# Experts phase: the down projection as a three-product F32R split with per-tile split of the down weights, a re-staggered tile pipeline on all engines, and scratch buffers moved onto reused SBUF

A Trainium2 kernel in raw Bass, reviewed for correctness before it was run.

## The reference

~~~python
import numpy as np
import jax
import jax.numpy as jnp
def _softmax(x, axis=-1):
    return jax.nn.softmax(x, axis=axis)
def _gelu(x):
    return jax.nn.gelu(x, approximate=True)
def _silu(x):
    return jax.nn.silu(x)
def _sigmoid(x):
    return jax.nn.sigmoid(x)
def _layernorm(x, axis=-1, eps=1e-05):
    m = jnp.mean(x, axis=axis, keepdims=True)
    v = jnp.var(x, axis=axis, keepdims=True)
    return (x - m) / jnp.sqrt(v + eps)
def _scatter_add(tgt, idx, src, axis=0):
    return tgt.at[idx].add(src)
def _segment_sum(src, seg, n):
    return jax.ops.segment_sum(src, seg, n)
kernel_name = 'mk_prb_d1_jaxref_r4_f7dfc9'
def setup_inputs(seed: int=0):
    np.random.seed(seed)
    _w = jnp.asarray
    def _L0_attn_setup():
        import jax, jax.numpy as jnp
        import numpy as np
        B, S, D, H = (2, 512, 512, 16)
        HD = D // H
        def _alibi_slopes(num_heads):
            ratio = 2.0 ** (-8.0 / num_heads)
            return ratio ** jnp.arange(1, num_heads + 1, dtype=jnp.float32)
        key = jax.random.key(seed)
        ks = jax.random.split(key, 9)
        sd = 1.0 / np.sqrt(D)
        inp = {'x': jax.random.normal(ks[0], (B, S, D), dtype=jnp.float32)}
        for i, name in enumerate(['Wq', 'Wk', 'Wv', 'Wo']):
            inp[name] = jax.random.normal(ks[1 + i], (D, D), dtype=jnp.float32) * sd
        for i, name in enumerate(['bq', 'bk', 'bv', 'bo']):
            inp[name] = jax.random.normal(ks[5 + i], (D,), dtype=jnp.float32) * 0.02
        return inp
    _L0_attn_in = _L0_attn_setup()
    def _L0_ffn_setup():
        import jax, jax.numpy as jnp
        import numpy as np
        E = 8
        TOP_K = 2
        D = 512
        F_E = 2048 // E
        EPS = 1e-06
        SCALE = E / TOP_K
        key = jax.random.key(seed)
        ks = jax.random.split(key, 6)
        B, S = (2, 512)
        std = 0.02
        return {'hidden_states': jax.random.normal(ks[0], (B, S, D), jnp.float32), 'router_w': jax.random.normal(ks[1], (E, D), jnp.float32) * std, 'norm_w': jnp.ones((D,), jnp.float32), 'gate_w': jax.random.normal(ks[2], (E, D, F_E), jnp.float32) * std, 'up_w': jax.random.normal(ks[3], (E, D, F_E), jnp.float32) * std, 'down_w': jax.random.normal(ks[4], (E, F_E, D), jnp.float32) * std}
    _L0_ffn_in = _L0_ffn_setup()
    _d = {'L0_attn_x': _L0_attn_in['x'], 'L0_attn_Wq': _L0_attn_in['Wq'], 'L0_attn_bq': _L0_attn_in['bq'], 'L0_attn_Wk': _L0_attn_in['Wk'], 'L0_attn_bk': _L0_attn_in['bk'], 'L0_attn_Wv': _L0_attn_in['Wv'], 'L0_attn_bv': _L0_attn_in['bv'], 'L0_attn_Wo': _L0_attn_in['Wo'], 'L0_attn_bo': _L0_attn_in['bo'], 'L0_ffn_router_w': _L0_ffn_in['router_w'], 'L0_ffn_norm_w': _L0_ffn_in['norm_w'], 'L0_ffn_gate_w': _L0_ffn_in['gate_w'], 'L0_ffn_up_w': _L0_ffn_in['up_w'], 'L0_ffn_down_w': _L0_ffn_in['down_w']}
    _x0 = _d['L0_attn_x']
    _d['L0_attn_x'] = jax.random.normal(jax.random.fold_in(jax.random.key(seed), 1), (2, 2048, 512), dtype=_x0.dtype)
    del _x0
    return _d
def reference(L0_attn_x, L0_attn_Wq, L0_attn_bq, L0_attn_Wk, L0_attn_bk, L0_attn_Wv, L0_attn_bv, L0_attn_Wo, L0_attn_bo, L0_ffn_router_w, L0_ffn_norm_w, L0_ffn_gate_w, L0_ffn_up_w, L0_ffn_down_w):
    def _L0_attn_ref(x, Wq, bq, Wk, bk, Wv, bv, Wo, bo):
        import jax, jax.numpy as jnp
        import numpy as np
        B, S, D, H = (2, 512, 512, 16)
        HD = D // H
        def _alibi_slopes(num_heads):
            ratio = 2.0 ** (-8.0 / num_heads)
            return ratio ** jnp.arange(1, num_heads + 1, dtype=jnp.float32)
        b, s, d = x.shape
        def proj(W, bias):
            return (x @ W + bias).reshape(b, s, H, HD).transpose(0, 2, 1, 3)
        q, k, v = (proj(Wq, bq), proj(Wk, bk), proj(Wv, bv))
        scores = jnp.einsum('bhqd,bhkd->bhqk', q, k) / jnp.sqrt(jnp.float32(HD))
        distances = jnp.arange(1 - s, 1, dtype=jnp.float32)
        bias = _alibi_slopes(H)[None, :, None, None] * distances[None, None, None, :]
        scores = scores + bias
        causal = jnp.tril(jnp.ones((s, s), dtype=bool))[None, None]
        scores = jnp.where(causal, scores, jnp.finfo(scores.dtype).min)
        attn = jax.nn.softmax(scores, axis=-1)
        ctx = jnp.einsum('bhqk,bhkd->bhqd', attn, v)
        ctx = ctx.transpose(0, 2, 1, 3).reshape(b, s, d)
        return ctx @ Wo + bo
    def _L0_ffn_ref(hidden_states, router_w, norm_w, gate_w, up_w, down_w):
        import jax, jax.numpy as jnp
        import numpy as np
        E = 8
        TOP_K = 2
        D = 512
        F_E = 2048 // E
        EPS = 1e-06
        SCALE = E / TOP_K
        B, S, Dm = hidden_states.shape
        T = B * S
        flat = hidden_states.reshape(T, Dm)
        xf = flat.astype(jnp.float32)
        var = jnp.mean(xf * xf, axis=-1, keepdims=True)
        router_in = norm_w * (xf * jax.lax.rsqrt(var + EPS)).astype(flat.dtype)
        logits = router_in @ router_w.T
        probs = jax.nn.softmax(logits, axis=-1)
        topw, topi = jax.lax.top_k(probs, TOP_K)
        topw = topw / jnp.sum(topw, axis=-1, keepdims=True)
        cw = jnp.zeros((T, E), flat.dtype).at[jnp.arange(T)[:, None], topi].add(topw)
        g = jnp.einsum('td,edf->tef', flat, gate_w)
        u = jnp.einsum('td,edf->tef', flat, up_w)
        a = jax.nn.silu(g) * u
        expert_out = jnp.einsum('tef,efd->ted', a, down_w)
        y = jnp.einsum('ted,te->td', expert_out, cw) * SCALE
        return y.reshape(B, S, Dm)
    x = L0_attn_x
    xn = _layernorm(x, axis=-1)
    x = x + _L0_attn_ref(xn, L0_attn_Wq, L0_attn_bq, L0_attn_Wk, L0_attn_bk, L0_attn_Wv, L0_attn_bv, L0_attn_Wo, L0_attn_bo) + _L0_ffn_ref(xn, L0_ffn_router_w, L0_ffn_norm_w, L0_ffn_gate_w, L0_ffn_up_w, L0_ffn_down_w)
    return x
_drawn_inputs = setup_inputs
def setup_inputs(seed=0):
    import zlib
    import numpy as np
    out = dict(_drawn_inputs(seed))
    spreads = {'L0_ffn_norm_w': (1.0, 0.2)}
    factors = {'L0_attn_bq': 8.0, 'L0_attn_bk': 8.0, 'L0_attn_bv': 3.213, 'L0_attn_bo': 3.144}
    for name, (base, spread) in spreads.items():
        noise = np.random.default_rng([zlib.crc32(name.encode()), seed]).standard_normal(out[name].shape)
        drawn = base * np.exp(spread * noise) if base else spread * noise
        out[name] = jnp.asarray(drawn.astype(out[name].dtype))
    for name, factor in factors.items():
        out[name] = (out[name] * factor).astype(out[name].dtype)
    return out
~~~

## The kernel before

This version passed the check below.

Parts that the change does not touch are left out, as marked.

~~~python
import collections
import itertools
from contextlib import ExitStack
import concourse.bass as bass
from concourse import mybir
F32 = mybir.dt.float32
F32R = mybir.dt.float32r
BF16 = mybir.dt.bfloat16
I32 = mybir.dt.int32
U32 = mybir.dt.uint32
ACT = mybir.ActivationFunctionType
ALU = mybir.AluOpType
AX = mybir.AxisListType
P = 128
B, S, D, H = 2, 2048, 512, 16
HD = D // H
E, TOP_K = 8, 2
F = 2048 // E
T = B * S
TT = T // P
QT = S // P
KD = D // P
KF = F // P
CH = 512
TPC = CH // P
NCH = T // CH
G = D // P
HPG = P // HD
NH = B * H
NMT = (TOP_K * T + E * (P - 1)) // P
LN_EPS, RMS_EPS = 1e-5, 1e-6
MOE_SCALE = E / TOP_K
SCALE = float(HD) ** -0.5
NEG = -float(2 ** 100)
ROW_BIAS, ROW_MAX, ROWS = 96, 98, 100
# ... lines 36 to 48 left out
S_UNITS = score_units()
NS = len(S_UNITS)
M_WIDE = 512
M_PARTS = S // M_WIDE
M_UNITS = [(qt, part) for qt in range(QT) for part in range((qt * P) // M_WIDE + 1)]
NM = len(M_UNITS)
M_SLOTS = NM + 1
# ... lines 56 to 68 left out
LAST_UNIT = [max(u for u in range(NS) for part in S_UNITS[u] if part[0] == qc) for qc in range(S // CH)]
KIND = "PPWPPPPPPWPPPPQPPPWPPQPQPPWPPWQPPP"
ORDER = ("SMMMVVVMVMMVLSSMVMLLSMVMMVOVSLMSMVSLSMLMLVSMSMVSLMLMLVMMOVSMSSVMMSVMVMDOSLMVLLSVSMVSVMSMVSMMVSMVMSLD"
         "LVSLMLLVMDLSMVSMMSSVMSVLSVXWVSLVLLDSOVSVLLS")
BACK = {'V': 8, 'L': 4, 'O': 1}
HEADS_RING = 3
P_RING = 9
P_SLOT = [*range(8), *range(9), *range(8), *range(9)]
assert len(P_SLOT) == NS
M_BUFS, S_BUFS = 3, 3
S_BANK = [u % S_BUFS for u in range(NS - 1)] + [1]
# ... lines 80 to 90 left out
ATTEND = attend_order()
FREE_TURNS = [i for i, (kind, u, back) in enumerate(ATTEND) if kind == "M" and "O" in [a[0] for a in ATTEND[:i]]]
LOOPS = (NH - 2) // HEADS_RING
# ... lines 94 to 101 left out
PV_START = max(units_between(u) for u in range(NS))
VS = 3 * HD
UW = 2 * P
NU = T // UW
IW = H * S // P
X_RING = 4
ROWS_RING = 8
QK_RING = 4
ST_DMAS = 7
STEPS_PER_PAIR = 34
# ... lines 112 to 123 left out
class Links:
# ... lines 125 to 132 left out
    def settle(self):
        self.eng.wait_ge(self.sem, self.base + self.n)
def attention_and_experts(nc, x, Wq, bq, Wk, bk, Wv, bv, Wo, bo, rwT, nw, gate_w, up_w, down_w,
                          cst, rows, alibi, spread, token_pairs, no_pairs, no_rows, out):
    with ExitStack() as top:
        def dram(name, shape, dt):
            return nc.dram_tensor(name, shape, dt).ap()
# ... lines 140 to 148 left out
        def sb(ctx, name, shape, dt):
            return ctx.enter_context(nc.sbuf_tensor(name, shape, dt))
        def ps(ctx, name, shape, dt=F32):
            return ctx.enter_context(nc.psum_tensor(name, shape, dt))
        def sem(ctx, name):
            return ctx.enter_context(nc.semaphore(name))
# ... lines 155 to 217 left out
def project(nc, sb, ps, sem, t):
# ... lines 219 to 221 left out
    NJ = 2 * G + TPC
    BANKS = 4
    FIRST_BANKS = 3
# ... lines 225 to 228 left out
    FIRST_MAXIMA = units[:NJ], units[NJ:]
# ... lines 230 to 234 left out
    with ExitStack() as ctx:
# ... lines 236 to 305 left out
        N_SMALL = 9
# ... lines 307 to 311 left out
        def _(sp):
# ... lines 313 to 340 left out
            def load_slot(n, r):
# ... lines 342 to 348 left out
                sp.dma_start(*bias).then_inc(st_loaded[r], 16)
            def chunk(c, par, load, last=False):
                sp.wait_ge(xn_ready, TPC * (c + 1))
                sp.dma_start(t["xn_d"][bass.ds(c * CH, CH), :].rearrange("(j p) d -> p j d", p=P),
# ... lines 353 to 389 left out
        def _(pool):
            def w_low(w):
                pool.wait_ge(w_hi_done, w + 1)
                nc.gpsimd.tensor_tensor(w_lo[:, w], w_from[w][:, :, :], w_hi[w][:, :, :].bitcast(F32),
                                        ALU.subtract).then_inc(w_split, 1)
            pool.wait_ge(xn_ready, TPC)
            for w in range(3):
# ... lines 397 to 399 left out
            pool.wait_ge(al_hi_ready, 1)
            nc.gpsimd.tensor_tensor(al[:, 1], al_raw[:, :], al[:, 0].bitcast(F32), ALU.subtract).then_inc(al_ready, 1)
            for par in range(2):
                nc.gpsimd.memset(v_rows[:, par, :, :, HD:2 * HD].bitcast(F32), 1.0).then_inc(v_ones, 1)
# ... lines 404 to 410 left out
            def v_low(c, par, j):
                pool.wait_ge(v_high_ready, TPC * c + j + 1)
                nc.gpsimd.tensor_tensor(v_rows[:, par, :, j, 2 * HD:VS], v_raw[:, j].rearrange("p (h w) -> p h w", h=H),
                                        v_rows[:, par, :, j, 0:HD].bitcast(F32), ALU.subtract).then_inc(v_low_ready, 1)
            pool.sem_inc(v_low_ready, TPC)
            with nc.gpsimd.Fori(0, NCH // 2 - 1) as i:
# ... lines 417 to 429 left out
        def _(act):
            def w_high(w):
                act.wait_ge(w_raw_loaded[w], 16)
                nc.scalar.activation(w_hi[w][:, :, :], w_from[w][:, :, :], ACT.Copy).then_inc(w_hi_done, 1)
            def deviation(c):
                act.wait_ge(ve_ready, c + 1)
# ... lines 436 to 445 left out
            def x_high(c, par, k):
                act.wait_ge(xt_ready, KD * c + k + 1)
                nc.scalar.activation(x_hi[par][:, k], xt[:, k % 2], ACT.Copy).then_inc(xh_ready, 1)
            def qk_high(c, g):
                act.wait_ge(pj_ready, NJ * c + g + 1)
# ... lines 451 to 453 left out
            def v_high(c, par, j):
# ... lines 455 to 457 left out
                nc.scalar.activation(v_rows[:, par, :, j, 0:HD], v_raw[:, j].rearrange("p (h w) -> p h w", h=H),
                                     ACT.Copy).then_inc(v_high_ready, 1)
            act.sem_inc(ssq_ready, 1)
            for p in range(QK_RING):
# ... lines 462 to 492 left out
        def _(dve):
# ... lines 494 to 500 left out
            def norm_stats(c, par):
# ... lines 502 to 508 left out
                step(last)
                nc.vector.tensor_scalar(ve[:, :], mv[:, :, 1], LN_EPS, None, ALU.add).then_inc(ve_ready, 1)
            def normalise(c, par):
                dve.wait_ge(sd_ready, c + 1)
                inverse_root(rstd[:, :], ve[:, :], sd[:, :])
                for j in range(TPC):
                    nc.vector.tensor_scalar(xs[par][:, j], xs[par][:, j], mv[:, j, 0:1], rstd[:, j:j + 1],
                                            ALU.subtract, ALU.mult).then_inc(xn_ready, 1)
            def mean_square(c):
                dve.wait_ge(ssq_ready, 1 + TPC * (c + 1))
                nc.vector.tensor_scalar(ms[:, :], ssq[:, :], 1.0 / D, RMS_EPS, ALU.mult, ALU.add).then_inc(ms_ready, 1)
            def router_scale(c, par):
                dve.wait_ge(rsd_ready, c + 1)
                inverse_root(rms[:, par], ms[:, :], rsd[:, :])
            def x_low(c, par, k):
                dve.wait_ge(xh_ready, KD * c + k + 1)
                nc.vector.tensor_tensor(x_lo[par][:, k], xt[:, k % 2], x_hi[par][:, k].bitcast(F32),
                                        ALU.subtract).then_inc(xl_ready, 1)
            def qk_low(c, g):
                dve.wait_ge(qk_hi_ready, 2 * G * c + g + 1)
                nc.vector.scalar_tensor_tensor(qk_lo[:, g % QK_RING], pj[:, g % BANKS], b_col[:, g // G, g % G:g % G + 1],
                                               qk_hi[:, g % QK_RING].bitcast(F32), ALU.add,
                                               ALU.subtract).then_inc(pj_used, 1)
            def keep_values(c, j):
                dve.wait_ge(pj_ready, NJ * c + 2 * G + j + 1)
                dve.wait_ge(v_low_ready, TPC * c + j + 1)
                if j == 0:
                    dve.wait_ge(w_split, 2)
                nc.vector.tensor_tensor(v_raw[:, j], pj[:, j % BANKS], bv_row[:, :], ALU.add).then_inc(pj_used, 1)
            def route(c, par):
                dve.wait_ge(r_ready, c + 1)
# ... lines 540 to 568 left out
            nc.vector.tensor_tensor(rw[:, :, E:2 * E], rw_raw[:, :, :], rw[:, :, 0:E].bitcast(F32),
                                    ALU.subtract).then_inc(rw_ready, 1)
            router_scale(0, 0)
            def take_maximum(m):
# ... lines 573 to 582 left out
            def maxima_rows():
# ... lines 584 to 588 left out
                nc.vector.tensor_tensor(m_rows[:, 1], mp[0:QT, 0:P], m_rows[:, 0].bitcast(F32),
                                        ALU.subtract).then_inc(m_rows_ready, 1)
            def chunk(c, par, ahead, last=False, first_maxima=None):
                def beside(g):
                    for m in first_maxima[g] if first_maxima else ():
# ... lines 594 to 629 left out
        def _(pe):
# ... lines 631 to 636 left out
            def maximum_tile(m):
# ... lines 638 to 646 left out
                nc.tensor.matmul(first_bank(m)[:, 0:w], q_st[0][0:ROW_MAX, qt * P:(qt + 1) * P],
                                 k_st[0][0:ROW_MAX, k0:k0 + w], start=True, stop=True).then_inc(m_scored, 1)
            def tile(c, g, pairs, maxima=()):
                pe.wait_ge(pj_used, NJ * c + g + 1)
# ... lines 651 to 682 left out
            for k in range(KD):
                transpose_x(0, 0, k)
            def chunk(c, par, ahead, last=False, first_maxima=((),) * NJ):
                pe.wait_ge(xl_ready, 2 + KD * (c + 1))
                pe.wait_ge(w_hi_done, 1)
# ... lines 688 to 703 left out
            pe.wait_ge(m_taken, M_SLOTS)
            nc.tensor.transpose(mp[0:QT, 0:P], m_max[:, :], ident).then_inc(m_scored, 1)
def attend(nc, sb, ps, sem, t):
    ident, pairs = t["ident"], t["pairs"]
# ... lines 708 to 711 left out
    with ExitStack() as ctx:
# ... lines 713 to 765 left out
        QCS = S // CH
# ... lines 767 to 772 left out
        def _(sp):
# ... lines 774 to 785 left out
            def store_context(n, qc):
                sp.wait_ge(o_added, 2 + QCS * n + qc + 1)
                at = slice(qc * CH, (qc + 1) * CH)
                sp.dma_start(t["ctx_d"][bass.ds(n * HD, HD), at], high_sums[0:HD, qc % 2, :]).then_inc(ctx_stored[qc % 2], 16)
                sp.dma_start(t["weight_sums_d"][bass.ds(n, 1), at], high_sums[HD:HD + 1, qc % 2, :]).then_inc(ctx_stored[qc % 2], 16)
            for p in range(2):
                sp.wait_ge(t["v_stored"][p], 16 + 16 * NCH // B // 2)
# ... lines 793 to 795 left out
            sp.wait_ge(q_ones, HEADS_RING)
            def step_n(n, r, load_ahead=True, maxima=True, before=True, after_sums=0, then=None):
                sums = 0
                if load_ahead:
# ... lines 800 to 810 left out
            def load_gate_up(e):
                for part, name in enumerate(("gate_w", "up_w")):
                    sp.dma_start(t["gu_raw"][:, bass.ds(e, 1), :, part * F:(part + 1) * F].rearrange("p a k f -> p (a k) f"),
                                 t[name][bass.ds(e, 1), :, :].rearrange("a (k p) f -> p (a k) f", p=P)).then_inc(gu_loaded, 16)
            def load_last_slot():
                sp.wait_ge(pv_done, PV_START + NS * (NH - 2))
# ... lines 817 to 856 left out
        def _(pool):
            def low_part(n, u):
                pool.wait_ge(p_ready, NS * n + u + 1)
                nc.gpsimd.tensor_tensor(*low_operands(u), ALU.subtract).then_inc(lo_ready_pool, 1)
            def step_n(n, before=True):
                for kind, u, back in ATTEND:
                    if kind == "L" and (before or not back):
# ... lines 864 to 873 left out
        def _(act):
# ... lines 875 to 877 left out
            def weights(n, u):
# ... lines 879 to 886 left out
                nc.scalar.activation(scores if KIND[u] == "Q" else probs[:, P_SLOT[u]], scores, ACT.Exp,
                                     scale=SCALE).then_inc(p_ready, 1)
            def take_sums(n, qc):
                act.wait_ge(pv_done, PV_START + NS * n + LAST_UNIT[qc] + 1)
                act.wait_ge(ctx_stored[qc % 2], 32 * (QCS // 2 * n + qc // 2 + 1))
                nc.scalar.activation(high_sums[:, qc % 2, :], o_ps[0:2 * HD, qc % 2, :], ACT.Copy).then_inc(o_copied, 1)
            def share_weights():
                act.wait_ge(gap_ready, 1)
                nc.scalar.activation(ratio[:, :], gap[:, :], ACT.Exp).then_inc(ratio_ready, 1)
            def step_n(n, before=True, share_at=None):
                for i, (kind, u, back) in enumerate(ATTEND):
                    if i == share_at:
# ... lines 899 to 909 left out
        def _(dve):
            step = Links(dve, dve_step)
            V = nc.vector
# ... lines 913 to 926 left out
            def low_part(n, u):
                dve.wait_ge(p_ready, NS * n + u + 1)
                V.tensor_tensor(probs_lo[:, P_SLOT[u]], s_ps[:, S_BANK[u]], probs_hi[:, P_SLOT[u]].bitcast(F32),
                                ALU.subtract).then_inc(lo_ready_dve, 1)
            def mask_scores(n, u):
                at = s_diagonals(u)
# ... lines 933 to 941 left out
            def maxima_rows(n):
# ... lines 943 to 945 left out
                step(V.tensor_copy(m_rows[:, 0], src))
                V.tensor_tensor(m_rows[:, 1], src, m_rows[:, 0].bitcast(F32), ALU.subtract).then_inc(m_rows_ready, 1)
            def add_sums(n, qc):
                dve.wait_ge(o_copied, QCS * n + qc + 1)
                high = high_sums[0:HD, qc % 2, :]
                V.tensor_tensor(high, o_ps[2 * HD:VS, qc % 2, :], high, ALU.add).then_inc(o_added, 1)
            numbers, firsts = t["rows_c"][:, 0:E], t["rows_c"][0:1, E:]
            shift = P.bit_length() - 1
            def place_tokens():
                top_val = t["top_val"]
                share = pairs[:, :, :, 1].bitcast(F32)
                V.tensor_tensor(gap[:, :], top_val[:, :, 1], top_val[:, :, 0], ALU.subtract).then_inc(gap_ready, 1)
                step.issue(V.tensor_copy(idx_f[:, :, :], t["top_idx"][:, :, 0:TOP_K]))
                yield
# ... lines 960 to 965 left out
                step.settle()
                V.tensor_tensor(both[:, :, :], hot[:, 0], hot[:, 1], ALU.add).then_inc(hot_ready, 1)
                yield
                yield
# ... lines 970 to 1074 left out
                V.tensor_copy(after[:, :], opens[:, :])
            def step_n(n, maxima=True, before=True, then=(), pieces=None):
                for i, (kind, u, back) in enumerate(ATTEND):
                    if back and not before:
# ... lines 1079 to 1103 left out
            def first_inverses():
# ... lines 1105 to 1108 left out
                dve.wait_ge(inv_hi_ready, 1)
                V.tensor_tensor(t["inv_lo"], t["inv"], t["inv_hi"].bitcast(F32), ALU.subtract).then_inc(inv_ready, 1)
            def split_wo():
                dve.wait_ge(spread_loaded, 16 * B)
# ... lines 1113 to 1124 left out
        def _(pe):
            def maximum_tile(n, r, m, first=False):
                qt, part = M_UNITS[m]
                k0, w = m_span(m)
# ... lines 1129 to 1132 left out
                nc.tensor.matmul(m_ps[:, m % M_BUFS, 0:w], q_st[r][0:ROW_MAX, qt * P:(qt + 1) * P],
                                 k_st[r][0:ROW_MAX, k0:k0 + w], start=True, stop=True).then_inc(m_scored, 1)
            def transpose_maxima(n):
                pe.wait_ge(m_taken, M_SLOTS * (n + 1))
                nc.tensor.transpose(m_ps[0:QT, NM % M_BUFS, 0:P], m_max[:, :], ident).then_inc(m_scored, 1)
            def score_tile(n, r, u, first=False):
                held, back = bank_before(u)
                if not (first and back):
# ... lines 1141 to 1148 left out
            def value_products(n, r, u):
                if KIND[u] == "W":
                    pe.wait_ge(p_ready, NS * n + u + 1)
                else:
                    pe.wait_ge(lo_ready_dve if KIND[u] == "Q" else lo_ready_pool, low_count(n, u))
                for qc, kt, q0, w, at in S_UNITS[u]:
                    if kt == 0:
# ... lines 1156 to 1166 left out
            def count_tokens():
# ... lines 1168 to 1170 left out
                nc.tensor.matmul(m_ps[:, 0, 0:TT * E], t["triu"], hot2, start=True, stop=True)
                nc.tensor.matmul(m_ps[:, 0, TT * E:2 * TT * E], t["ones"], hot2, start=True, stop=True).then_inc(counted, 1)
            def step_n(n, r, v_round, st_round=None, before=True):
                maxima = st_round is not None
                r1 = (r + 1) % HEADS_RING
# ... lines 1176 to 1202 left out
def output(nc, sb, ps, sem, t):
    TPU = UW // P
    KH = KD // 2
    BATCH_UNITS = NU // B
# ... lines 1207 to 1212 left out
    with ExitStack() as ctx:
# ... lines 1214 to 1243 left out
        def _(sp):
# ... lines 1245 to 1254 left out
            def load_down(e):
                sp.dma_start(w_down[:, e], t["down_w"][e].rearrange("(k p) n -> p k n", p=P)).then_inc(w_down_loaded, 16)
            load_sums(0)
            sp.dma_start(inv, inverse_rows(t["weight_sums_d"][H:NH, :])).then_inc(weight_sums_loaded, 16)
# ... lines 1259 to 1316 left out
        def _(act):
# ... lines 1318 to 1320 left out
            for u in range(NU):
                act.wait_ge(ctx_ready, u + 1)
                act.wait_ge(projected, u + 1)
                nc.scalar.activation(ctx_hi[:, u % 2], sums[:, u % 2], ACT.Copy).then_inc(hi_ready, 1)
                nc.scalar.activation(half(w_hi, u), half(w_raw, u), ACT.Copy).then_inc(w_hi_ready, 1)
        @block.vector
        def _(dve):
            V = nc.vector
            dve.sem_inc(taken, 2 * TPU)
            def context(u):
                dve.wait_ge(sums_loaded[u % 2], 16 * (u // 2 + 1))
                dve.wait_ge(inv_spread, u // 2 + 1)
                V.tensor_tensor(sums[:, u % 2], sums[:, u % 2], inv_ps[:, :, u % 2 * UW:(u % 2 + 1) * UW],
                                ALU.mult).then_inc(ctx_ready, 1)
            def context_low(u):
                dve.wait_ge(hi_ready, u + 1)
                V.tensor_tensor(ctx_lo[:, u % 2], sums[:, u % 2], ctx_hi[:, u % 2].bitcast(F32), ALU.subtract).then_inc(lo_ready, 1)
            def weights_low(u):
                dve.wait_ge(w_hi_ready, u + 1)
                V.tensor_tensor(half(w_lo, u), half(w_raw, u), half(w_hi, u).bitcast(F32), ALU.subtract)
            def take(u):
                r = u % X_RING
                dve.wait_ge(x_loaded[r], 16 * (u // X_RING + 1))
                V.tensor_tensor(xb[:, r], xb[:, r], bo_row[:, :].unsqueeze(1).to_broadcast([P, TPU, D]),
                                ALU.add).then_inc(xb_ready, 1)
                dve.wait_ge(projected, 2 + u + 1)
                dve.wait_ge(xb_ready, u + 1)
                for j in range(TPU):
                    V.tensor_tensor(xb[:, r, j], out_ps[:, u % 2, j], xb[:, r, j], ALU.add).then_inc(taken, 1)
            context(0)
            dve.wait_ge(weight_sums_loaded, 16)
# ... lines 1352 to 1355 left out
            dve.wait_ge(inv_hi_ready, 1)
            V.tensor_tensor(inv_lo, inv, inv_hi.bitcast(F32), ALU.subtract).then_inc(inv_ready, 1)
            for u in range(NU):
                if u + 1 < NU:
# ... lines 1360 to 1369 left out
                b, at = 2 * pair // BATCH_UNITS, 2 * pair % BATCH_UNITS * UW
                rows = slice(2 * H * b, 2 * H * (b + 1))
                if b:
                    pe.wait_ge(inv_loaded, 32)
                if pair:
                    pe.wait_ge(ctx_ready, 2 * pair)
                for g in range(G):
                    last = nc.tensor.matmul(inv_ps[:, g], spread[rows, g * P:(g + 1) * P], inv_st[rows, at:at + 2 * UW],
                                            start=True, stop=True)
                last.then_inc(inv_spread, 1)
            spread_inverses(0)
            for u in range(NU):
                pe.wait_ge(hi_ready, u + 1)
                pe.wait_ge(taken, TPU * (u + 1))
                for n, (lhs, w) in enumerate(((ctx_hi, wo_hi), (ctx_hi, wo_lo), (ctx_lo, wo_hi))):
                    if n == 2:
                        pe.wait_ge(lo_ready, u + 1)
                    for j in range(TPU):
                        for g in range(G):
                            last = nc.tensor.matmul(out_ps[:, u % 2, j], lhs[:, u % 2, g, j * P:(j + 1) * P], w[:, g, :],
                                                    start=(g == 0 and n == 0), stop=(g == G - 1 and n == 2))
                last.then_inc(projected, 1)
                if u % 2 == 0 and u + 2 < NU:
                    spread_inverses(u // 2 + 1)
def experts(nc, sb, ps, sem, t):
    ident, tile_expert, add_after, lists = t["ident"], t["tile_expert"], t["add_after"], t["lists"]
    w_hi, w_lo, w_down, out = t["w_hi"], t["w_lo"], t["w_down"], t["out"]
    xg, xg_loaded, rows, rows_ready = t["xg"], t["xg_loaded"], t["tile_rows"], t["rows_ready"]
    w_down_loaded, stored = t["w_down_loaded"], t["stored"]
    R = ROWS_RING
    with ExitStack() as ctx:
        sb(ctx, "w_down_place", [P, E, KF, D], F32)
        share = sb(ctx, "share", [P, 2], F32)
        x_hi, x_lo = (t["at"](name, t["k_at"] + 8 * D * a, [P, 2, KD, P], F32R) for a, name in enumerate(("ex_hi", "ex_lo")))
        y = t["at"]("y", t["q_at"], [P, 2, D], F32)
        th = sb(ctx, "th", [P, 2, F], F32)
        gated = sb(ctx, "gated", [P, 2, F], F32)
        inner = sb(ctx, "inner", [P, 2, F], F32)
        inner_t = sb(ctx, "inner_t", [P, 2, KF, P], F32)
        xt_ps = ps(ctx, "xt_ps", [P, 2, KD, P])
        h_ps = ps(ctx, "h_ps", [P, 2, 2 * F])
        it_ps = ps(ctx, "it_ps", [P, 2, CH])
        y_ps = ps(ctx, "y_ps", [P, 2, D])
        held = sem(ctx, "held")
        share_ready = sem(ctx, "share_ready")
        x_turned = sem(ctx, "x_turned")
        x_hi_ready = sem(ctx, "ex_hi_ready")
        x_lo_ready = sem(ctx, "ex_lo_ready")
        h_ready = sem(ctx, "h_ready")
        th_ready = sem(ctx, "th_ready")
        gated_ready = sem(ctx, "gated_ready")
        inner_ready = sem(ctx, "inner_ready")
        inner_turned = sem(ctx, "inner_turned")
        inner_t_ready = sem(ctx, "inner_t_ready")
        y_made = sem(ctx, "y_made")
        y_scaled = sem(ctx, "y_scaled")
        added = [sem(ctx, f"added{p}") for p in range(2)]
        block = ctx.enter_context(nc.Block())
        def over_tiles(engine, step, at=0):
            loops = (NMT - 3) // 2
            with engine.Fori(at, loops) as i:
                for p in range(2):
                    step(2 * i + p, p, NMT)
            for tile in range(2 * loops, NMT):
                step(tile, tile % 2, NMT - tile)
        @block.sync
        def _(sp):
            for e in (6, 7, 4, 5):
                if e == 4:
                    for r in (2, 3):
                        sp.wait_ge(stored[r], 16 * (NU // X_RING) + 16)
                sp.dma_start(w_down[:, e], t["down_w"][e].rearrange("(k p) n -> p k n", p=P)).then_inc(w_down_loaded, 16)
        @block.gpsimd
        def _(pool):
            def hold():
                pool.sem_inc(held, 1)
            def take_rows(n, r):
                nc.gpsimd.tensor_copy(rows[:, r % R:r % R + 1], lists[:, bass.ds(n, 1), 0]).then_inc(rows_ready, 1)
            def fetch(n, r):
                p = r % 2
                pool.wait_ge(x_turned, n + 1)
                pool.wait_ge(rows_ready, n + 1)
                hold()
                nc.gpsimd.indirect_dma_start(out=xg[p][:, :], out_offset=None, in_=t["xn_d"],
                                             in_offset=bass.IndirectOffsetOnAxis(ap=rows[:, r % R:r % R + 1], axis=0)
                                             ).then_inc(xg_loaded[p], 16)
            def take_shares(n, p):
                nc.gpsimd.tensor_copy(share[:, p:p + 1], lists[:, bass.ds(n, 1), 1].bitcast(F32)).then_inc(share_ready, 1)
            def add_rows(n, r, first):
                p = r % 2
                if not first:
                    after = pool.value_load(add_after[0:1, bass.ds(n, 1)], min_val=16, max_val=16 * (NMT // 2 + 1))
                    pool.wait_ge(added[1 - p], after)
                elif n:
                    pool.wait_ge(added[1 - p], 16)
                pool.wait_ge(y_scaled, 2 + n + 1)
                hold()
                nc.gpsimd.indirect_dma_start(out=out, out_offset=bass.IndirectOffsetOnAxis(ap=rows[:, r:r + 1], axis=0),
                                             in_=y[:, p, :], in_offset=None, compute_op=ALU.add).then_inc(added[p], 16)
            pool.sem_inc(x_turned, 2)
            take_shares(0, 0)
            for n in range(2, 4):
                fetch(n, n)
            for r in range(X_RING):
                pool.wait_ge(stored[r], 16 * (NU // X_RING) + 16)
            def step(n, r, left, first=False):
                add_rows(n, r, first)
                if left > 4:
                    fetch(n + 4, r + 4)
                if left > 1:
                    take_shares(n + 1, (r + 1) % 2)
                if left > 5:
                    take_rows(n + 5, r + 5)
            loops = (NMT - 5) // R
            for n in range(R):
                step(n, n, NMT, first=n < 3)
            with nc.gpsimd.Fori(1, loops) as i:
                for r in range(R):
                    step(R * i + r, r, NMT)
            for n in range(R * loops, NMT):
                step(n, n % R, NMT - n)
            for p in range(2):
                pool.wait_ge(added[p], 16 * len(range(p, NMT, 2)))
        @block.scalar
        def _(act):
            def high(n, p):
                act.wait_ge(x_turned, 2 + n + 1)
                act.wait_ge(h_ready, n + 1)
                nc.scalar.activation(x_hi[:, p], xt_ps[:, p], ACT.Copy).then_inc(x_hi_ready, 1)
            def half_tanh(n, p):
                act.wait_ge(h_ready, 2 + n + 1)
                act.wait_ge(inner_ready, n + 1)
                nc.scalar.activation(th[:, p], h_ps[:, p, 0:F], ACT.Tanh, scale=0.5).then_inc(th_ready, 1)
            def scale(n, p, first):
                act.wait_ge(y_made, 2 + n + 1)
                act.wait_ge(share_ready, n + 1)
                if not first:
                    act.wait_ge(added[p], 16 * (n // 2))
                nc.scalar.activation(y[:, p], y_ps[:, p], ACT.Copy, scale=share[:, p:p + 1]).then_inc(y_scaled, 1)
            act.sem_inc(y_scaled, 2)
            high(0, 0)
            high(1, 1)
            half_tanh(0, 0)
            def step(n, p, left, first=False):
                if left > 1:
                    half_tanh(n + 1, 1 - p)
                if left > 2:
                    high(n + 2, p)
                scale(n, p, first)
            for n in range(2):
                step(n, n, NMT, first=True)
            over_tiles(nc.scalar, step, at=1)
        @block.vector
        def _(dve):
            V = nc.vector
            def low(n, p):
                dve.wait_ge(x_hi_ready, n + 1)
                V.tensor_tensor(x_lo[:, p], xt_ps[:, p], x_hi[:, p].bitcast(F32), ALU.subtract).then_inc(x_lo_ready, 1)
            def gate(n, p):
                dve.wait_ge(th_ready, n + 1)
                V.scalar_tensor_tensor(gated[:, p], th[:, p], 1.0, h_ps[:, p, 0:F], ALU.add, ALU.mult).then_inc(gated_ready, 1)
                dve.wait_ge(gated_ready, n + 1)
                dve.wait_ge(inner_turned, n + 1)
                V.scalar_tensor_tensor(inner[:, p], gated[:, p], 0.5, h_ps[:, p, F:2 * F], ALU.mult, ALU.mult).then_inc(inner_ready, 1)
            def take_turned(n, p):
                dve.wait_ge(inner_turned, 2 + n + 1)
                dve.wait_ge(y_made, n + 1)
                V.tensor_copy(inner_t[:, p], it_ps[:, p, 0:F].rearrange("p (k n) -> p k n", k=KF)).then_inc(inner_t_ready, 1)
            for s in (x_lo_ready, inner_ready, inner_t_ready):
                dve.sem_inc(s, 2)
            low(0, 0)
            low(1, 1)
            gate(0, 0)
            def step(n, p, left):
                take_turned(n, p)
                if left > 1:
                    gate(n + 1, 1 - p)
                if left > 2:
                    low(n + 2, p)
            over_tiles(nc.vector, step)
        @block.tensor
        def _(pe):
            def expert_of(n):
                return pe.value_load(tile_expert[0:1, bass.ds(n, 1)], min_val=0, max_val=E - 1)
            def turn_rows(n, p):
                pe.wait_ge(xg_loaded[p], 16 * (n // 2 + 1))
                pe.wait_ge(x_lo_ready, n + 1)
                for k in range(KD):
                    last = nc.tensor.transpose(xt_ps[:, p, k], xg[p][:, k * P:(k + 1) * P], ident)
                last.then_inc(x_turned, 1)
            def gate_up(n, p, e):
                pe.wait_ge(x_lo_ready, 2 + n + 1)
                pe.wait_ge(inner_ready, n + 1)
                for k in range(KD):
                    for m, (lhs, w) in enumerate(((x_hi, w_hi), (x_hi, w_lo), (x_lo, w_hi))):
                        rhs = w[:, bass.ds(e, 1), k, :].rearrange("p a f -> p (a f)")
                        last = nc.tensor.matmul(h_ps[:, p], lhs[:, p, k], rhs, start=(k == 0 and m == 0),
                                                stop=(k == KD - 1 and m == 2))
                last.then_inc(h_ready, 1)
            def turn_inner(n, p):
                pe.wait_ge(inner_ready, 2 + n + 1)
                pe.wait_ge(inner_t_ready, n + 1)
                for k in range(KF):
                    last = nc.tensor.transpose(it_ps[:, p, k * P:(k + 1) * P], inner[:, p, k * P:(k + 1) * P], ident)
                last.then_inc(inner_turned, 1)
            def down(n, p, e):
                pe.wait_ge(w_down_loaded, 16 * E)
                pe.wait_ge(inner_t_ready, 2 + n + 1)
                pe.wait_ge(y_scaled, n + 1)
                for k in range(KF):
                    rhs = w_down[:, bass.ds(e, 1), k, :].rearrange("p a n -> p (a n)")
                    last = nc.tensor.matmul(y_ps[:, p], inner_t[:, p, k], rhs, start=(k == 0), stop=(k == KF - 1))
                last.then_inc(y_made, 1)
            for s in (h_ready, inner_turned, y_made):
                pe.sem_inc(s, 2)
            turn_rows(0, 0)
            turn_rows(1, 1)
            gate_up(0, 0, expert_of(0))
            at_hand = {}
            def step(n, p, left):
                e = at_hand.pop(p, None) if p else expert_of(n)
                if left > 1:
                    at_hand[1 - p] = expert_of(n + 1)
                turn_inner(n, p)
                if left > 1:
                    gate_up(n + 1, 1 - p, at_hand[1 - p])
                if left > 2:
                    turn_rows(n + 2, p)
                down(n, p, e)
            over_tiles(nc.tensor, step)
def kernel(**inputs):
    import numpy as np
    import concourse.bacc as bacc
    from concourse.bass_utils import run_bass_kernel_spmd
    pre = {n: np.ascontiguousarray(a) for n, a in inputs.items()}
    i, j = np.arange(P)[:, None], np.arange(P)[None, :]
    f32 = np.float32
    def columns(a):
        return np.ascontiguousarray(a.reshape(KD, P, -1).transpose(1, 0, 2).reshape(P, -1))
    arrays = {
        "x": pre["L0_attn_x"].reshape(T, D),
        "Wq": pre["L0_attn_Wq"], "bq": columns(pre["L0_attn_bq"]), "Wk": pre["L0_attn_Wk"], "bk": columns(pre["L0_attn_bk"]),
        "Wv": pre["L0_attn_Wv"], "bv": pre["L0_attn_bv"], "Wo": pre["L0_attn_Wo"], "bo": pre["L0_attn_bo"],
        "rwT": columns(pre["L0_ffn_router_w"].T), "nw": columns(pre["L0_ffn_norm_w"]),
        "gate_w": pre["L0_ffn_gate_w"], "up_w": pre["L0_ffn_up_w"], "down_w": pre["L0_ffn_down_w"],
        "cst": np.concatenate([i == j, np.where(j <= i, 0.0, NEG), np.where(j >= i, 0.0, NEG), i < j,
                               np.ones((P, P))], axis=1).astype(f32),
        "rows": np.tile(np.concatenate([np.arange(E), P * np.arange(NMT + 1)]).astype(f32), (P, 1)),
        "alibi": ((2.0 ** (-8.0 / H)) ** np.arange(1, H + 1)[:, None] * np.arange(1 - S, 1)[None, :] / SCALE).astype(f32),
        "spread": np.tile(np.arange(H)[:, None] == np.arange(D)[None, :] // HD, (2, 1)).astype(f32),
        "token_pairs": np.stack([np.repeat(i + P * np.arange(TT)[None, :], TOP_K, axis=1),
                                 np.zeros((P, TT * TOP_K))], axis=-1).reshape(P, -1).astype(np.int32),
        "no_pairs": np.stack([T + np.arange(NMT * P) // NMT, np.zeros(NMT * P)], axis=-1).reshape(P, -1).astype(np.int32),
        "no_rows": np.zeros((P, D), f32),
    }
    nc = bacc.Bacc("TRN2", target_bir_lowering=False, num_devices=1)
    args = {n: nc.dram_tensor(f"in_{n}", a.shape, mybir.dt.from_np(a.dtype), kind="ExternalInput").ap()
            for n, a in arrays.items()}
    args["out"] = nc.dram_tensor("out", (T + P, D), F32, kind="ExternalOutput").ap()
    attention_and_experts(nc, **args)
    r = run_bass_kernel_spmd(nc, [{f"in_{n}": a for n, a in arrays.items()}], core_ids=[0])
    return np.asarray(r.results[0]["out"])[:T].reshape(B, S, D)
~~~

## The change

The down projection of each expert tile stops being a plain F32 matmul. Its activations and weights are each split into a rounded high part and a remainder in F32R, and the product becomes high×high, high×low and low×high. The weights are split per tile: ScalarE writes `wd_hi`, VectorE writes `wd_lo`, both double buffered in regions that earlier phases no longer need. The pipeline is re-staggered so that `down(n - 1)` and `scale(n - 2)` run in step n, and row fetches run five tiles ahead.

~~~diff
--- before.py
+++ after.py
@@ -1399,14 +1399,17 @@
     R = ROWS_RING
     with ExitStack() as ctx:
         sb(ctx, "w_down_place", [P, E, KF, D], F32)
         share = sb(ctx, "share", [P, 2], F32)
+        wd_hi = [t["at"]("wd_hi0", t["inv_at"], [P, KF, D], F32R), t["at"]("wd_hi1", t["q_at"] + 8 * D, [P, KF, D], F32R)]
+        wd_lo = [t["at"]("wd_lo0", t["inv_at"] + 4 * KF * D, [P, KF, D], F32R), sb(ctx, "wd_lo1", [P, KF, D], F32R)]
         x_hi, x_lo = (t["at"](name, t["k_at"] + 8 * D * a, [P, 2, KD, P], F32R) for a, name in enumerate(("ex_hi", "ex_lo")))
         y = t["at"]("y", t["q_at"], [P, 2, D], F32)
-        th = sb(ctx, "th", [P, 2, F], F32)
-        gated = sb(ctx, "gated", [P, 2, F], F32)
+        th = [t["at"]("th0", t["v_at"], [P, F], F32), t["at"]("th1", t["v_at"] + 4 * (IW + 2 * D), [P, F], F32)]
+        gated = sb(ctx, "gated", [P, F], F32)
         inner = sb(ctx, "inner", [P, 2, F], F32)
-        inner_t = sb(ctx, "inner_t", [P, 2, KF, P], F32)
+        inner_hi = sb(ctx, "inner_hi", [P, 2, KF, P], F32R)
+        inner_lo = sb(ctx, "inner_lo", [P, 2, KF, P], F32R)
         xt_ps = ps(ctx, "xt_ps", [P, 2, KD, P])
         h_ps = ps(ctx, "h_ps", [P, 2, 2 * F])
         it_ps = ps(ctx, "it_ps", [P, 2, CH])
         y_ps = ps(ctx, "y_ps", [P, 2, D])
@@ -1419,13 +1422,22 @@
         th_ready = sem(ctx, "th_ready")
         gated_ready = sem(ctx, "gated_ready")
         inner_ready = sem(ctx, "inner_ready")
         inner_turned = sem(ctx, "inner_turned")
-        inner_t_ready = sem(ctx, "inner_t_ready")
+        inner_hi_ready = sem(ctx, "inner_hi_ready")
+        inner_lo_ready = sem(ctx, "inner_lo_ready")
+        wd_hi_ready = sem(ctx, "wd_hi_ready")
+        wd_lo_ready = sem(ctx, "wd_lo_ready")
         y_made = sem(ctx, "y_made")
         y_scaled = sem(ctx, "y_scaled")
         added = [sem(ctx, f"added{p}") for p in range(2)]
         block = ctx.enter_context(nc.Block())
+        def expert_of(eng, n):
+            return eng.value_load(tile_expert[0:1, bass.ds(n, 1)], min_val=0, max_val=E - 1)
+        def down_of(e):
+            return w_down[:, bass.ds(e, 1), :, :].rearrange("p a k n -> p (a k) n")
+        def turned(p):
+            return it_ps[:, p, 0:F].rearrange("p (k n) -> p k n", k=KF)
         def over_tiles(engine, step, at=0):
             loops = (NMT - 3) // 2
             with engine.Fori(at, loops) as i:
                 for p in range(2):
@@ -1467,21 +1479,22 @@
                 nc.gpsimd.indirect_dma_start(out=out, out_offset=bass.IndirectOffsetOnAxis(ap=rows[:, r:r + 1], axis=0),
                                              in_=y[:, p, :], in_offset=None, compute_op=ALU.add).then_inc(added[p], 16)
             pool.sem_inc(x_turned, 2)
             take_shares(0, 0)
-            for n in range(2, 4):
+            for n in range(2, 5):
                 fetch(n, n)
+            take_rows(5, 5)
             for r in range(X_RING):
                 pool.wait_ge(stored[r], 16 * (NU // X_RING) + 16)
             def step(n, r, left, first=False):
+                if left > 5:
+                    fetch(n + 5, r + 5)
                 add_rows(n, r, first)
-                if left > 4:
-                    fetch(n + 4, r + 4)
                 if left > 1:
                     take_shares(n + 1, (r + 1) % 2)
-                if left > 5:
-                    take_rows(n + 5, r + 5)
-            loops = (NMT - 5) // R
+                if left > 6:
+                    take_rows(n + 6, r + 6)
+            loops = (NMT - 6) // R
             for n in range(R):
                 step(n, n, NMT, first=n < 3)
             with nc.gpsimd.Fori(1, loops) as i:
                 for r in range(R):
@@ -1498,9 +1511,17 @@
                 nc.scalar.activation(x_hi[:, p], xt_ps[:, p], ACT.Copy).then_inc(x_hi_ready, 1)
             def half_tanh(n, p):
                 act.wait_ge(h_ready, 2 + n + 1)
                 act.wait_ge(inner_ready, n + 1)
-                nc.scalar.activation(th[:, p], h_ps[:, p, 0:F], ACT.Tanh, scale=0.5).then_inc(th_ready, 1)
+                nc.scalar.activation(th[p][:, :], h_ps[:, p, 0:F], ACT.Tanh, scale=0.5).then_inc(th_ready, 1)
+            def inner_high(n, p):
+                act.wait_ge(inner_turned, 2 + n + 1)
+                act.wait_ge(y_made, n + 1)
+                nc.scalar.activation(inner_hi[:, p], turned(p), ACT.Copy).then_inc(inner_hi_ready, 1)
+            def down_high(n, p):
+                e = expert_of(act, n)
+                act.wait_ge(y_made, n + 1)
+                nc.scalar.activation(wd_hi[p][:, :, :], down_of(e), ACT.Copy).then_inc(wd_hi_ready, 1)
             def scale(n, p, first):
                 act.wait_ge(y_made, 2 + n + 1)
                 act.wait_ge(share_ready, n + 1)
                 if not first:
@@ -1509,49 +1530,58 @@
             act.sem_inc(y_scaled, 2)
             high(0, 0)
             high(1, 1)
             half_tanh(0, 0)
-            def step(n, p, left, first=False):
+            act.wait_ge(w_down_loaded, 16 * E)
+            def step(n, p, left, early=False):
+                if not (early and n < 2):
+                    scale(n - 2, p, early)
+                if left > 2:
+                    high(n + 2, p)
+                down_high(n, p)
                 if left > 1:
                     half_tanh(n + 1, 1 - p)
-                if left > 2:
-                    high(n + 2, p)
-                scale(n, p, first)
-            for n in range(2):
-                step(n, n, NMT, first=True)
-            over_tiles(nc.scalar, step, at=1)
+                inner_high(n, p)
+            for n in range(4):
+                step(n, n % 2, NMT, early=True)
+            over_tiles(nc.scalar, step, at=2)
+            for n in (NMT - 2, NMT - 1):
+                scale(n, n % 2, False)
         @block.vector
         def _(dve):
             V = nc.vector
             def low(n, p):
                 dve.wait_ge(x_hi_ready, n + 1)
                 V.tensor_tensor(x_lo[:, p], xt_ps[:, p], x_hi[:, p].bitcast(F32), ALU.subtract).then_inc(x_lo_ready, 1)
             def gate(n, p):
                 dve.wait_ge(th_ready, n + 1)
-                V.scalar_tensor_tensor(gated[:, p], th[:, p], 1.0, h_ps[:, p, 0:F], ALU.add, ALU.mult).then_inc(gated_ready, 1)
+                V.scalar_tensor_tensor(gated[:, :], th[p][:, :], 1.0, h_ps[:, p, 0:F], ALU.add, ALU.mult).then_inc(gated_ready, 1)
                 dve.wait_ge(gated_ready, n + 1)
                 dve.wait_ge(inner_turned, n + 1)
-                V.scalar_tensor_tensor(inner[:, p], gated[:, p], 0.5, h_ps[:, p, F:2 * F], ALU.mult, ALU.mult).then_inc(inner_ready, 1)
-            def take_turned(n, p):
-                dve.wait_ge(inner_turned, 2 + n + 1)
-                dve.wait_ge(y_made, n + 1)
-                V.tensor_copy(inner_t[:, p], it_ps[:, p, 0:F].rearrange("p (k n) -> p k n", k=KF)).then_inc(inner_t_ready, 1)
-            for s in (x_lo_ready, inner_ready, inner_t_ready):
+                V.scalar_tensor_tensor(inner[:, p], gated[:, :], 0.5, h_ps[:, p, F:2 * F], ALU.mult, ALU.mult).then_inc(inner_ready, 1)
+            def inner_low(n, p):
+                dve.wait_ge(inner_hi_ready, n + 1)
+                V.tensor_tensor(inner_lo[:, p], turned(p), inner_hi[:, p].bitcast(F32), ALU.subtract).then_inc(inner_lo_ready, 1)
+            def down_low(n, p):
+                e = expert_of(dve, n)
+                dve.wait_ge(wd_hi_ready, n + 1)
+                V.tensor_tensor(wd_lo[p][:, :, :], down_of(e), wd_hi[p][:, :, :].bitcast(F32), ALU.subtract
+                                ).then_inc(wd_lo_ready, 1)
+            for s in (x_lo_ready, inner_ready, inner_lo_ready):
                 dve.sem_inc(s, 2)
             low(0, 0)
             low(1, 1)
             gate(0, 0)
             def step(n, p, left):
-                take_turned(n, p)
+                if left > 2:
+                    low(n + 2, p)
+                down_low(n, p)
                 if left > 1:
                     gate(n + 1, 1 - p)
-                if left > 2:
-                    low(n + 2, p)
+                inner_low(n, p)
             over_tiles(nc.vector, step)
         @block.tensor
         def _(pe):
-            def expert_of(n):
-                return pe.value_load(tile_expert[0:1, bass.ds(n, 1)], min_val=0, max_val=E - 1)
             def turn_rows(n, p):
                 pe.wait_ge(xg_loaded[p], 16 * (n // 2 + 1))
                 pe.wait_ge(x_lo_ready, n + 1)
                 for k in range(KD):
@@ -1567,37 +1597,39 @@
                                                 stop=(k == KD - 1 and m == 2))
                 last.then_inc(h_ready, 1)
             def turn_inner(n, p):
                 pe.wait_ge(inner_ready, 2 + n + 1)
-                pe.wait_ge(inner_t_ready, n + 1)
+                pe.wait_ge(inner_lo_ready, n + 1)
                 for k in range(KF):
                     last = nc.tensor.transpose(it_ps[:, p, k * P:(k + 1) * P], inner[:, p, k * P:(k + 1) * P], ident)
                 last.then_inc(inner_turned, 1)
-            def down(n, p, e):
-                pe.wait_ge(w_down_loaded, 16 * E)
-                pe.wait_ge(inner_t_ready, 2 + n + 1)
+            def down(n, p):
+                pe.wait_ge(wd_lo_ready, n + 1)
+                pe.wait_ge(inner_lo_ready, 2 + n + 1)
                 pe.wait_ge(y_scaled, n + 1)
                 for k in range(KF):
-                    rhs = w_down[:, bass.ds(e, 1), k, :].rearrange("p a n -> p (a n)")
-                    last = nc.tensor.matmul(y_ps[:, p], inner_t[:, p, k], rhs, start=(k == 0), stop=(k == KF - 1))
+                    for m, (lhs, w) in enumerate(((inner_hi, wd_hi), (inner_hi, wd_lo), (inner_lo, wd_hi))):
+                        last = nc.tensor.matmul(y_ps[:, p], lhs[:, p, k], w[p][:, k, :], start=(k == 0 and m == 0),
+                                                stop=(k == KF - 1 and m == 2))
                 last.then_inc(y_made, 1)
             for s in (h_ready, inner_turned, y_made):
                 pe.sem_inc(s, 2)
             turn_rows(0, 0)
             turn_rows(1, 1)
-            gate_up(0, 0, expert_of(0))
-            at_hand = {}
-            def step(n, p, left):
-                e = at_hand.pop(p, None) if p else expert_of(n)
-                if left > 1:
-                    at_hand[1 - p] = expert_of(n + 1)
-                turn_inner(n, p)
-                if left > 1:
-                    gate_up(n + 1, 1 - p, at_hand[1 - p])
+            gate_up(0, 0, expert_of(pe, 0))
+            def step(n, p, left, first=False):
+                e = expert_of(pe, n + 1) if left > 1 else None
                 if left > 2:
                     turn_rows(n + 2, p)
-                down(n, p, e)
-            over_tiles(nc.tensor, step)
+                if left > 1:
+                    gate_up(n + 1, 1 - p, e)
+                turn_inner(n, p)
+                if not first:
+                    down(n - 1, 1 - p)
+            for n in range(2):
+                step(n, n, NMT, first=n == 0)
+            over_tiles(nc.tensor, step, at=1)
+            down(NMT - 1, (NMT - 1) % 2)
 def kernel(**inputs):
     import numpy as np
     import concourse.bacc as bacc
     from concourse.bass_utils import run_bass_kernel_spmd
~~~

## The check

The check is the build for the chip, then a run in the instruction-level simulator with its race detector on. The run must end, and the outputs must be finite and agree with the reference within bounds. The ways it can end:

A. it passes
B. a data race: two accesses to the same memory (SBUF, PSUM or DRAM) that nothing orders, a PSUM bank conflict among them
C. a semaphore race: a wait that different increments can meet, or an increment or clear that is not ordered with a wait and can change what the wait sees
D. deadlock or hang: instructions wait on each other for ever, whether the build finds the cycle, the simulator stops, or the run times out
E. NaN or inf turns up in an output or on the way
F. wrong values: finite, but they differ from the reference by more than the check allows
G. a read of memory that was never written or still holds another tile's data, or an access out of bounds
H. the build refuses the kernel: no space, an operand or instruction that the hardware rules do not allow, or a check of the builder such as low-precision accumulation
I. the chip stops the program with an error

## The review, before the run

NMT = 9208 // 128 = 71. `over_tiles` has 34 loop trips and a static tail of 68, 69 and 70.

**Trip coverage.**
- PE runs steps 0 and 1 statically, 2..67 in the loop, then the tail and `down(70)`, so tiles 0..70 each get one `down`.
- ACT runs 0..3 statically and 4..67 with `at=2`. `scale(n - 2)` covers 0..68, and the two trailing calls add 69 and 70.
- DVE starts at 0.
- Pool has `loops = 65 // 8 = 8`, so the loop covers 8..63. The smallest `left` there is 8, above the `> 6` guard. Tile 64 issues fetch 69 and `take_rows(70)`, and tile 65 issues fetch 70.

**Deadlock.** Write TR for turn_rows, GU for gate_up, TI for turn_inner, D for down.
- PE step n needs DVE step n-1, ACT step n-1 and `fetch(n+2)`, the first action of pool step n-3.
- ACT step n needs PE step n and A(n-4), the add of tile n-4.
- DVE step n needs ACT step n.
- Pool step n needs TR(n+3), which opens PE step n+1, and `scale(n)` in ACT step n+2.
- `scale(n-2)` needs `take_shares(n-2)` from pool step n-3, which follows A(n-3) and hence `scale(n-3)` in ACT step n-1.
- All edges point backward. At the start, `fetch(4)` needs only TR(2), and `fetch(5)` only TR(3).

**New buffers.**
- `wd_hi[p]`: `act.wait_ge(y_made, n + 1)` means D(n-2) is done, and D(n-2) itself waited for `wd_lo_ready`, so both readers have finished. `wd_lo[p]` follows through `wd_hi_ready`.
- `inner_hi` is guarded by the same `y_made` value, and `inner_lo` follows `inner_hi_ready`.
- `it_ps[p]`: TI(n) waits `inner_lo_ready` ≥ n+1, so the DVE read of n-2 is over. Each p is one bank, and ACT and DVE reads are chained.
- `th[p]`: `inner_ready` ≥ n+1 means gate(n-2) is finished.
- `y_ps`, `h_ps`, `xt_ps` and `x_hi`/`x_lo` keep their guards in the new order.
- `w_down`: ACT waits for all 128 counts, and DVE and PE inherit that through `wd_hi_ready` and `wd_lo_ready`.

**Row ring.** `take_rows(n+6)` overwrites slot (n-2) % 8. Before it, `add_rows(n)` waited for `scale(n)`, which waited `added[p]` ≥ 16·(n//2), so add n-2 has completed. For n = 2, `scale(2)` already runs with `first` false. `fetch(4)` needs five rows ready, as it did before, and `take_rows(5)` supplies the sixth. One fetch per parity is in flight, so `xg_loaded` is unambiguous.

**`gated`, now one buffer.** gate(n+1) writes it after gate(n) read it. `th_ready` ≥ n+2 proves only gate(n-1), so no semaphore covers this write-after-read. Both accesses are on VectorE, in program order, with `inner_low`, `low` and `down_low` between them. The read-after-write inside `gate` still has `dve.wait_ge(gated_ready, n + 1)`. The Trainium skill's VectorE page warns of a same-engine read-after-write, which is the other direction. An in-order queue should cover this one.

**Placement.**
- `wd_hi0` and `wd_lo0` fill 8192 bytes from `inv_at`, the size of one 2048-column inverse tensor.
- `wd_hi1` starts at `q_at + 8 * D`, exactly where the 4096-byte `y` ends.
- `th0` and `th1` are 1024 bytes each at offsets 0 and 5120. The gap of `2 * D` words fits the two `xg` tiles.
- First writes follow PE's first experts work, which comes after all PE work of the output phase. Stack allocations grow from about 8.2 KB to 11.3 KB. The address map is not shown, so this rests on inference.

**Shapes and numerics.** `down_of(e)` merges a unit dim and gives [128, 2, 512], the shape of `wd_hi`. `turned(p)` is [128, 2, 128], the shape of `inner_hi`. Both matmul operands are F32R and were written as F32R. Each accumulation group of six starts at k=0, m=0 and stops at k=1, m=2. The dropped low×low term is negligible. PSUM stays at eight banks. The expert index on ACT and DVE is a bounded `value_load` of an array that PE already reads.

Least trusted place: the single `gated` buffer, then the reused addresses.

A 0.71, B 0.12, C 0.02, D 0.03, E 0.01, F 0.03, G 0.03, H 0.05, I 0.00

Forecast: A

## The result

The version failed with a data race.

~~~text
RaceCondition: Single-core race (core 0)
WRITE(gated) without proper synchronization with prior op READ(gated) which is DVE instruction #3079, but this WRITE is only synchronized with DVE instructions through #3078.
Prior Instruction I-8894 : DVE TensorScalarPtr wait:S[inner_turned]>=1 out=[dt.float32@inner_set:[[512, 128], [1, 256]]] in=[dt.float32@gated_set:[[256, 128], [1, 256]], 0.5, dt.float32@h_ps_set+256:[[1024, 128], [1, 256]]] op0=AluOpType.mult reverse0=False op1=AluOpType.mult reverse1=False apply_transpose=False is_tensor_scalar_addr=False is_scalar_tensor_tensor=True is_tensor_tensor_scan=False negate_second_output=False  update:S[inner_ready]++1
Current Instruction I-8932 : DVE TensorScalarPtr wait:S[th_ready]>=R[DVE_tmp_8929] out=[dt.float32@gated_set:[[256, 128], [1, 256]]] in=[dt.float32@th1_7892_set:[[256, 128], [1, 256]], 1, dt.float32@h_ps_set+512:[[1024, 128], [1, 256]]] op0=AluOpType.add reverse0=False op1=AluOpType.mult reverse1=False apply_transpose=False is_tensor_scalar_addr=False is_scalar_tensor_tensor=True is_tensor_tensor_scan=False negate_second_output=False  update:S[gated_ready]++1
~~~

## The repair

A later version passed the same check. Against the failing version:

~~~diff
--- before.py
+++ after.py
@@ -1548,18 +1548,19 @@
                 scale(n, n % 2, False)
         @block.vector
         def _(dve):
             V = nc.vector
             def low(n, p):
                 dve.wait_ge(x_hi_ready, n + 1)
                 V.tensor_tensor(x_lo[:, p], xt_ps[:, p], x_hi[:, p].bitcast(F32), ALU.subtract).then_inc(x_lo_ready, 1)
             def gate(n, p):
                 dve.wait_ge(th_ready, n + 1)
+                dve.wait_ge(inner_ready, 2 + n)
                 V.scalar_tensor_tensor(gated[:, :], th[p][:, :], 1.0, h_ps[:, p, 0:F], ALU.add, ALU.mult).then_inc(gated_ready, 1)
                 dve.wait_ge(gated_ready, n + 1)
                 dve.wait_ge(inner_turned, n + 1)
                 V.scalar_tensor_tensor(inner[:, p], gated[:, :], 0.5, h_ps[:, p, F:2 * F], ALU.mult, ALU.mult).then_inc(inner_ready, 1)
             def inner_low(n, p):
                 dve.wait_ge(inner_hi_ready, n + 1)
                 V.tensor_tensor(inner_lo[:, p], turned(p), inner_hi[:, p].bitcast(F32), ALU.subtract).then_inc(inner_lo_ready, 1)
             def down_low(n, p):
                 e = expert_of(dve, n)
~~~

## Why

The change halves the scratch buffer `gated`. It was `sb(ctx, "gated", [P, 2, F], F32)` and becomes `sb(ctx, "gated", [P, F], F32)`, so every tile now uses the same bytes. In `gate`, the first instruction writes `gated`, and the second reads it and increments `inner_ready`. The next tile's write must come after that read, and nothing waits for the read.

**What the waits prove.** `inner_ready` is seeded with 2, so the second instruction of gate(m) raises it to m + 3. The only wait inside gate(n+1) before it writes `gated` is `th_ready` ≥ n+2, which half_tanh(n+1) supplies. That call waits `inner_ready` ≥ n+2, which gate(n-1) has already reached. The read in gate(n) raises the count to n+3, and that value is not asked for.

The other waits before the write do not help. In PE step n, `gate_up(n + 1, …)` comes before `turn_inner(n, p)`, so the tanh input can be ready without gate(n) being proven done. The wait for `wd_hi_ready` ≥ n+1 in `down_low(n)` leads back through `y_made` ≥ n+1 to D(n-2). On PE that follows TI(n-1), so it proves only gate(n-1). `inner_low(n)` would prove gate(n) through TI(n), but the new DVE step places it after `gate(n + 1, 1 - p)`.

**The message.** The prior instruction waits the constant `S[inner_turned]>=1`, reads `gated_set` and writes `inner_set` with no offset. That is the static `gate(0, 0)`. The current instruction waits on a register, so it is in the loop. It reads `th1` and `h_ps_set+512`, so its p is 1.

DVE starts its loop at 0, and its first step calls gate(1, 1). There the write needs `th_ready` ≥ 2, and half_tanh(1) waits `inner_ready` ≥ 2, which the seed already meets. A later trip would have proven gate(0), so this is the first one. DVE is synchronised through #3078 and the read is #3079. That fits the wait on `gated_ready`, which covers the first half of gate(0) only.

**Why it was safe before.** With two halves, gate(n+1) reused the half read by gate(n-1), which `th_ready` does cover. The old step also ran `take_turned(n, p)` first, whose wait `inner_turned` ≥ n+3 proved gate(n). By this count, either the second half or the old order would have been enough alone (not run). Dropping both left the write open.

**The repair.** The single added line, `dve.wait_ge(inner_ready, 2 + n)`, stands before the write. The count 2 + n is what gate(n-1)'s second instruction reaches, so the read of `gated` has completed before the next write is issued. For n = 0 it is met by the seed. It cannot deadlock, because the increment comes from an earlier instruction of the same engine.

The line adds a real completion wait, so it cures the ordering and does not merely silence the check. The repair has no unrelated lines, and the version with it passed. As far as this check sees, that run also clears the rest of the change: the moved buffers, the per-tile weight split and the re-staggered steps.

Whether the unsynchronised write ever gave a wrong value is not settled. The failing run reports an ordering fault, not a bad number.

## On a chip

Harm on a chip looks unlikely but is not excluded. The Trainium skill's VectorE page describes a pipeline flush after each Vector instruction, though it adds that a next instruction which is not held starts earlier. Between instructions of one engine it measures stale data only for a read after a write, while in the reported pair a write follows a read with `low` and `down_low` in between. Nothing shown measures that direction, so what is certain is only that the checker objects.

## The review in hindsight

The review found the exact place and did the exact arithmetic: "`th_ready` ≥ n+2 proves only gate(n-1), so no semaphore covers this write-after-read." It named this buffer as least trusted, then closed the point with "An in-order queue should cover this one" and forecast a pass, with 0.12 on B.

The unchecked step was that program order on one engine counts as ordering for the race detector. The check was a run with the detector on, so a pair of accesses that no semaphore orders needed a reason why the detector would accept it. None was found in the code. The skill passage it cited covers the other direction and gave no licence for this one.

The code hinted otherwise. `gate` waits on its own engine's `gated_ready` between two neighbouring instructions, and `take` in the output phase waits on its own `xb_ready`. The old version's two halves, together with the `inner_ready` wait in `half_tanh`, gave the same reuse a semaphore.

The review also listed `inner_low` among the instructions between the two accesses. For the pair that failed, gate(0) to gate(1), only `low(2)` and `down_low(0)` stand between. In later steps the one between is `inner_low(n - 1)`, which proves only gate(n-1).

Its other closures, on coverage, deadlock, the row ring and placement, agree with the passing repaired version.

## What to carry to other kernels

When a change drops a double buffer to a single one, recount every reuse at distance one instead of two: the wait that guarded the buffer usually still proves only the older tile. Do the same when steps are reordered, because a wait that came earlier in the step may have been carrying the order. In this run the race detector did not accept program order on VectorE as settling a write after a read. Once the count shows that no semaphore and no explicit drain covers such a pair, treat it as a failure even if both instructions sit in one queue.
